# A change to a kernel

A Trainium2 kernel in Tile. Each change is traced through the code before it is run; then its result is given, and at the end why.

## The inputs

From the reference program:

~~~python
kernel_name = 'mk_conv_preact_d2_conv_nhwc768_6fa7ff'
def setup_inputs(seed: int = 0):
    np.random.seed(seed)
    _w = jnp.asarray
    def _rec_inputs():
        import jax
        import jax.numpy as jnp
        _gk = jax.random.key(seed)
        x = -0.0005963 + 1.001 * jax.random.normal(jax.random.fold_in(_gk, 1), (4, 32, 32, 768), jnp.float32)
        return x
    x = _rec_inputs()
    def _L0_conv_setup():
        import jax, jax.numpy as jnp
        import numpy as np
        NUM_HEADS = 12
        def _get_rel_pos(size: int, rel_pos: jnp.ndarray) -> jnp.ndarray:
            coords = jnp.arange(size)[:, None] - jnp.arange(size)[None, :] + (size - 1)
            return rel_pos[coords]
        key = jax.random.key(seed)
        ks = jax.random.split(key, 6)
        C = 768
        hd = C // NUM_HEADS
        H = W = 32
        x = jax.random.normal(ks[0], (4, H, W, C), dtype=jnp.float32)
        Wqkv = jax.random.normal(ks[1], (C, 3 * C), dtype=jnp.float32) * 0.02
        Wproj = jax.random.normal(ks[2], (C, C), dtype=jnp.float32) * 0.02
        bproj = jax.random.normal(ks[3], (C,), dtype=jnp.float32) * 0.02
        rel_pos_h = jax.random.normal(ks[4], (2 * H - 1, hd), dtype=jnp.float32) * 0.02
        rel_pos_w = jax.random.normal(ks[5], (2 * W - 1, hd), dtype=jnp.float32) * 0.02
        return {'x': x, 'Wqkv': Wqkv, 'Wproj': Wproj, 'bproj': bproj, 'rel_pos_h': rel_pos_h, 'rel_pos_w': rel_pos_w}
    _L0_conv_all = _L0_conv_setup()
    _L0_conv_in = {k: v for k, v in _L0_conv_all.items() if k in ('Wqkv', 'Wproj', 'bproj', 'rel_pos_h', 'rel_pos_w', )}
    del _L0_conv_all
    def _L1_conv_setup():
        import jax, jax.numpy as jnp
        import numpy as np
        NUM_HEADS = 12
        def _rel_index(size):
            return jnp.arange(size)[:, None] - jnp.arange(size)[None, :] + (size - 1)
        key = jax.random.key(seed)
        ks = jax.random.split(key, 7)
        B, H, W, C = (192, 14, 14, 768)
        d = C // NUM_HEADS
        L = 2 * 14 - 1
        return {'x': jax.random.normal(ks[0], (B, H, W, C), dtype=jnp.float32), 'qkv_w': jax.random.normal(ks[1], (3 * C, C), dtype=jnp.float32) * 0.02, 'qkv_b': jax.random.normal(ks[2], (3 * C,), dtype=jnp.float32) * 0.02, 'proj_w': jax.random.normal(ks[3], (C, C), dtype=jnp.float32) * 0.02, 'proj_b': jax.random.normal(ks[4], (C,), dtype=jnp.float32) * 0.02, 'rel_pos_h': jax.random.normal(ks[5], (L, d), dtype=jnp.float32) * 0.02, 'rel_pos_w': jax.random.normal(ks[6], (L, d), dtype=jnp.float32) * 0.02}
    _L1_conv_all = _L1_conv_setup()
    _L1_conv_in = {k: v for k, v in _L1_conv_all.items() if k in ('qkv_w', 'qkv_b', 'proj_w', 'proj_b', 'rel_pos_h', 'rel_pos_w', )}
    del _L1_conv_all
    return {
        "x": x,
        "L0_conv_Wqkv": _L0_conv_in["Wqkv"],
        "L0_conv_Wproj": _L0_conv_in["Wproj"],
        "L0_conv_bproj": _L0_conv_in["bproj"],
        "L0_conv_rel_pos_h": _L0_conv_in["rel_pos_h"],
        "L0_conv_rel_pos_w": _L0_conv_in["rel_pos_w"],
        "L1_conv_qkv_w": _L1_conv_in["qkv_w"],
        "L1_conv_qkv_b": _L1_conv_in["qkv_b"],
        "L1_conv_proj_w": _L1_conv_in["proj_w"],
        "L1_conv_proj_b": _L1_conv_in["proj_b"],
        "L1_conv_rel_pos_h": _L1_conv_in["rel_pos_h"],
        "L1_conv_rel_pos_w": _L1_conv_in["rel_pos_w"],
    }
~~~

## The kernel

This version passes the check below.

~~~python
from contextlib import ExitStack
import concourse.bass as bass
import concourse.tile as tile
from concourse import mybir
from concourse._compat import with_exitstack
FP = mybir.dt.float32
AF = mybir.ActivationFunctionType
ALU = mybir.AluOpType
ENGINES = {getattr(mybir.EngineType, e) for e in ("PE", "DVE", "Activation", "Pool", "SP")}
P = 128
B, HW, C = 4, 32, 768
S = HW * HW
NH, D = 12, 64
NC = C // P
NT = S // P
NG, GS = 32, C // 32
EPS = 1e-5
SCALE = D ** -0.5
HALF = 512
LAYERS = 2
NP = NH // 2
FULL = 2 * HW - 1
BIG = 3.0e38
NX, NY = 2 * NC, NC + NC // 2
TOP, LOW = slice(0, D), slice(D, P)
@with_exitstack
def attention_blocks(ctx: ExitStack, tc: tile.TileContext, a: dict, out: bass.AP):
    nc = tc.nc
    PSUM = bass.MemoryType.PSUM
    const = ctx.enter_context(tc.tile_pool(name="const", bufs=1))
    wpool = ctx.enter_context(tc.tile_pool(name="weights", bufs=1))
    wopool = ctx.enter_context(tc.tile_pool(name="wo", bufs=2))
    xpool = ctx.enter_context(tc.tile_pool(name="x", bufs=1))
    apool = ctx.enter_context(tc.tile_pool(name="attn", bufs=6))
    qkpool = ctx.enter_context(tc.tile_pool(name="qk", bufs=2))
    vpool = ctx.enter_context(tc.tile_pool(name="v", bufs=3))
    scpool = ctx.enter_context(tc.tile_pool(name="sc", bufs=6))
    tmppool = ctx.enter_context(tc.tile_pool(name="tmp", bufs=1))
    tbpool = ctx.enter_context(tc.tile_pool(name="tb", bufs=2))
    ptpool = ctx.enter_context(tc.tile_pool(name="pt", bufs=2))
    relpool = ctx.enter_context(tc.tile_pool(name="rel", bufs=2))
    iopool = ctx.enter_context(tc.tile_pool(name="io", bufs=4))
    small = ctx.enter_context(tc.tile_pool(name="small", bufs=4))
    dram = ctx.enter_context(tc.tile_pool(name="scratch", bufs=1, space=bass.MemoryType.DRAM))
    dram2 = ctx.enter_context(tc.tile_pool(name="scratch2", bufs=2, space=bass.MemoryType.DRAM))
    ps_s = ctx.enter_context(tc.tile_pool(name="ps_s", bufs=2, space=PSUM))
    ps_m = ctx.enter_context(tc.tile_pool(name="ps_m", bufs=2, space=PSUM))
    mid = [dram.tile([C, S], FP, tag=f"mid{b}", name=f"mid{b}") for b in range(B)]
    srcs = [[a["x"][b] for b in range(B)], mid]
    dsts = [mid, [out[b] for b in range(B)]]
    images = [(l, b) for l in range(LAYERS) for b in range(B)]
    NI = len(images)
    NPAIR = NI * NP
    w_of, wo_of = {}, {}
    tiles = [xpool.tile([P, HALF], FP, tag=f"x{k}", name=f"x{k}") for k in range(NX + NY)]
    x_of, y_of = {0: tiles[:NX]}, {0: tiles[NX:]}
    def make_room(im):
        x, y = x_of[im - 1], y_of[im - 1]
        x_of[im] = y[NC:] + x[:NC] + y[:3]
        y_of[im] = y[3:NC] + x[NC:]
    def load_x(im, c, i, to=None):
        l, b = images[im]
        to = x_of[im][i * NC + c] if to is None else to
        nc.sync.dma_start(
            out=to, in_=srcs[l][b][c * P : (c + 1) * P, i * HALF : (i + 1) * HALF]
        )
    def load_w(g, which):
        im, pair = divmod(g, NP)
        if which == 2:
            w = wpool.tile([P, NC, 2 * P], FP, tag="wv", name=f"wv_{g}")
            src = a[f"wv{images[im][0]}"][pair // 2]
        else:
            w = wpool.tile([P, NC, P], FP, tag=f"w{which}", name=f"w_{g}_{which}")
            src = a[f"wqk{images[im][0]}"][pair, which]
        w_of[g, which] = w
        nc.sync.dma_start(out=w, in_=src.rearrange("p (c o) -> p c o", c=NC))
    for c in range(NC):
        for i in range(2):
            load_x(0, c, i)
    for which in range(3):
        load_w(0, which)
    tabs = {}
    def load_table(l):
        tabs[l] = const.tile([P, 2, 2 * HW], FP, tag="tab", name=f"tab{l}")
        nc.gpsimd.memset(tabs[l], 0.0)
        for i, ax in enumerate("hw"):
            src = a[f"rel{ax}{l}"]
            nc.sync.dma_start(out=tabs[l][:, i, FULL - src.shape[1] : FULL], in_=src)
    def scale_table(l):
        tab = tabs[l]
        for i, ax in enumerate("hw"):
            n = a[f"rel{ax}{l}"].shape[1]
            if n < FULL:
                nc.gpsimd.tensor_copy(
                    tab[:, i, : FULL - n],
                    tab[:, i, FULL - n : FULL - n + 1].to_broadcast([P, FULL - n]),
                )
        nc.gpsimd.tensor_scalar(tab, tab, 1.0 / SCALE, None, ALU.mult)
        tabs[l] = tab.rearrange("p a r -> p (a r)")
    load_table(0)
    scale_table(0)
    bo = []
    for l in range(LAYERS):
        t = const.tile([P, NC], FP, tag=f"bo{l}", name=f"bo{l}")
        nc.sync.dma_start(out=t, in_=a[f"bo{l}"])
        bo.append(t)
    bqkv = const.tile([P, 3, NP], FP, tag="bqkv", name="bqkv")
    nc.sync.dma_start(out=bqkv, in_=a["bqkv1"].rearrange("p (k n) -> p k n", k=3))
    mv_of = {
        im: const.tile([P, NC, 2], FP, tag=f"mv{im}", name=f"mv_{im}") for im in range(NI)
    }
    half_stats = {}
    def stats(im, c, i, x):
        if i == 0:
            half_stats[im] = small.tile([P, 2, 6], FP, tag="st", name=f"st_{im}_{c}")
        st = half_stats[im]
        nc.vector.bn_stats(st[:, i, :], x)
        if i == 1:
            nc.vector.bn_aggr(mv_of[im][:, c, :], st.rearrange("p i s -> p (i s)"))
    def norm(im):
        per = dram2.tile([C, 2], FP, tag="per", name=f"per_{im}")
        back = dram2.tile([C, 2], FP, tag="back", name=f"back_{im}")
        g = small.tile([NG, 2, GS, 2], FP, tag="g", bufs=1, name=f"g_{im}")
        st = small.tile([NG, 2, 6], FP, tag="gst", bufs=1, name=f"gst_{im}")
        mv = small.tile([NG, 3, 2], FP, tag="gmv", bufs=1, name=f"gmv_{im}")
        nrm = small.tile([P, NC, 2], FP, tag="nrm", bufs=2, name=f"nrm_{im}")
        queue = nc.sync if im else nc.scalar
        def gather():
            queue.dma_start(out=per.rearrange("(c p) s -> p c s", p=P), in_=mv_of[im])
        def by_group():
            queue.dma_start(out=g[:, 0, :, :], in_=per.rearrange("(g k) s -> g k s", k=GS))
        def groups():
            for k in range(2):
                nc.vector.bn_stats(st[:, k, :], g[:, 0, :, k])
                nc.vector.bn_aggr(mv[:, k, :], st[:, k, :])
            nc.vector.tensor_scalar(mv[:, 2, 0:1], mv[:, 0, 1:2], mv[:, 1, 0:1], EPS, ALU.add, ALU.add)
            nc.scalar.activation(mv[:, 2, 1:2], mv[:, 2, 0:1], AF.Sqrt)
        def inverses():
            nc.vector.reciprocal(mv[:, 2, 0:1], mv[:, 2, 1:2])
            for k, x in enumerate((mv[:, 0, 0:1], mv[:, 2, 0:1])):
                nc.vector.tensor_copy(g[:, 1, :, k], x.to_broadcast([NG, GS]))
            queue.dma_start(out=back.rearrange("(g k) s -> g k s", k=GS), in_=g[:, 1, :, :])
        def spread():
            queue.dma_start(out=nrm, in_=back.rearrange("(c p) s -> p c s", p=P))
        def apply(c, i):
            x = x_of[im][i * NC + c]
            (nc.gpsimd if im else nc.vector).tensor_scalar(
                x, x, nrm[:, c, 0:1], nrm[:, c, 1:2], ALU.subtract, ALU.mult
            )
        return {1: gather, 2: by_group, 4: groups, 5: inverses, 7: spread}, apply
    qk_of, v_of, rel_of, t_of = {}, {}, {}, {}
    def plain(g):
        return g % NP == 0 or g == 1
    def add(to, t, x, bias=None):
        if bias is None:
            nc.vector.tensor_tensor(to, t, x, ALU.add)
        else:
            nc.vector.scalar_tensor_tensor(to, t, bias, x, ALU.add, ALU.add)
    def project_in(g, unit):
        im, pair = divmod(g, NP)
        xs, ys = x_of[im], y_of[im]
        if unit == 0:
            for which in range(2):
                tag = "qk"[which]
                qk_of[g, which] = qkpool.tile([P, S], FP, tag=tag, name=f"{tag}_{g}")
        if plain(g):
            which, i = divmod(unit, 2)
            w, x = w_of[g, which], xs[i * NC : (i + 1) * NC]
        else:
            w, x = (
                (w_of[g, 0], xs[:NC]), (w_of[g, 4], ys[NC:]),
                (w_of[g, 3], xs[NC:]), (w_of[g, 1], ys[:NC]),
            )[unit]
        t = ps_m.tile([P, 2, HALF], FP, tag="m", name=f"pj_{g}_{unit}")
        for c in range(len(x)):
            for a in range(2):
                rows = slice(a * D, (a + 1) * D)
                nc.tensor.matmul(
                    t[:, a, :], lhsT=w[rows, c, :], rhs=x[c][rows, :],
                    start=(c == 0), stop=(c == len(x) - 1),
                )
            if c < len(x) - 1:
                yield True
        by = lambda x: x.rearrange("p (m a) -> p a m", a=4)
        t = [by(t[:, a, :]) for a in range(2)]
        q = [by(qk_of[g, 0][:, i * HALF : (i + 1) * HALF]) for i in range(2)]
        k = qk_of[g, 1].rearrange("p (a m) -> p a m", a=4)
        k = [k[:, :, i * P : (i + 1) * P] for i in range(2)]
        bias = [None, None]
        if images[im][0]:
            bias = [bqkv[:, which, pair : pair + 1] for which in range(2)]
        if plain(g):
            to = k[i]
            if which == 0:
                to = qk_of[g, 0][:, i * HALF : (i + 1) * HALF].rearrange("p (m a) -> p m a", a=4)
                t = [x.rearrange("p a m -> p m a") for x in t]
            if images[im][0] == 0:
                nc.scalar.copy(to, t[0])
            else:
                nc.scalar.activation(to, t[0], AF.Identity, bias=bias[which])
            add(to, t[1], to)
        elif unit == 0:
            nc.scalar.copy(k[0], t[0])
            add(q[0], t[1], k[0], bias[0])
        elif unit == 1:
            add(k[0], t[0], k[0])
            add(k[0], t[1], k[0])
        elif unit == 2:
            add(k[1], t[0], k[0])
            add(q[1], t[1], k[1], bias[0])
        else:
            add(k[1], t[0], k[1], bias[1])
            add(k[0], t[0], k[0], bias[1])
            nc.vector.tensor_tensor(k[0], k[0], t[1], ALU.subtract)
        if unit in ((0, 1) if plain(g) else (0, 2)):
            (later if g else mid).append(lambda: positions(g, 1 if unit else 0))
        if g + 1 < NPAIR:
            if unit == (1 if plain(g) else 0):
                later.append(lambda: load_w(g + 1, 0))
            if unit == 3:
                early.append(lambda: load_w(g + 1, 1))
        yield True
    def sum_weights(g):
        w = w_of[g, 0], w_of[g, 1]
        w3 = w_of[g, 3] = wpool.tile([P, NC, P], FP, tag="w3", name=f"w_{g}_3")
        w4 = w_of[g, 4] = wpool.tile([P, NC // 2, P], FP, tag="w4", name=f"w_{g}_4")
        def first():
            nc.scalar.copy(w3[TOP], w[1][LOW])
        def second():
            nc.vector.tensor_tensor(w3[TOP], w3[TOP], w[1][TOP], ALU.add)
            nc.gpsimd.tensor_tensor(w3[LOW], w3[TOP], w[0][TOP], ALU.subtract)
            nc.vector.tensor_tensor(w4[TOP], w3[TOP, :3], w[0][TOP, :3], ALU.subtract)
            nc.vector.tensor_tensor(w4[LOW], w3[TOP, 3:], w[0][TOP, 3:], ALU.subtract)
            nc.gpsimd.tensor_tensor(w3[LOW], w[0][LOW], w3[LOW], ALU.subtract)
            nc.gpsimd.tensor_tensor(w[1][TOP], w[0][TOP], w[1][TOP], ALU.subtract)
        return first, second
    def sum_input(im, n):
        xs, ys = x_of[im], y_of[im]
        if n < NC:
            a, b, y, z = xs[n], xs[NC + n], ys[n], ys[NC + n % 3]
            nc.scalar.copy(y[LOW], b[TOP])
            nc.vector.tensor_tensor(y[TOP], b[LOW], y[LOW], ALU.subtract)
            if n < 3:
                nc.vector.tensor_tensor(z[TOP], y[TOP], a[TOP], ALU.add)
                nc.vector.tensor_tensor(y[LOW], y[TOP], a[TOP], ALU.add)
                nc.vector.tensor_tensor(y[LOW], y[LOW], a[LOW], ALU.subtract)
            else:
                nc.vector.tensor_tensor(z[LOW], y[TOP], a[TOP], ALU.add)
                nc.vector.tensor_tensor(y[LOW], z[LOW], a[LOW], ALU.subtract)
            return
        for c in range(3 * (n - NC), 3 * (n - NC) + 3):
            a, b = xs[c], xs[NC + c]
            (nc.gpsimd if c < 3 else nc.vector).tensor_tensor(b[TOP], b[TOP], a[TOP], ALU.subtract)
    def project_values(g, i):
        im, pair = divmod(g, NP)
        xs, w = x_of[im], w_of[g, 2]
        if i == 0:
            for h in range(2):
                v_of[g + h] = vpool.tile([P, NT, P], FP, tag="v", name=f"v_{g + h}")
        t = ps_m.tile([P, 2, 2, 2 * P], FP, tag="m", name=f"pv_{g}_{i}")
        for k in range(2):
            at = 2 * (i % 2) + k
            for c in range(NC):
                for a in range(2):
                    rows = slice(a * D, (a + 1) * D)
                    nc.tensor.matmul(
                        t[:, a, k, :],
                        lhsT=xs[i // 2 * NC + c][rows, at * P : (at + 1) * P], rhs=w[rows, c, :],
                        start=(c == 0), stop=(c == NC - 1),
                    )
                if c % 2 and (k, c) != (1, NC - 1):
                    yield True
        for h in range(2):
            to = v_of[g + h][:, 2 * i : 2 * i + 2, :]
            cols = slice(h * P, (h + 1) * P)
            part = v_of[g + h][:, 2 * i + 4 : 2 * i + 6, :] if i < 2 and g else to
            if i < 2 or g == 0:
                nc.scalar.copy(part, t[:, 0, :, cols])
            else:
                nc.vector.tensor_tensor(to, t[:, 0, :, cols], to, ALU.add)
            nc.vector.tensor_tensor(to, t[:, 1, :, cols], part, ALU.add)
        if i == 3 and g + 2 < NPAIR:
            later.append(lambda: load_w(g + 2, 2))
        yield True
    def positions(g, i):
        l = images[g // NP][0]
        q = qk_of[g, 0]
        if i == 0:
            t_of[g] = dram2.tile([S, 2 * P], FP, tag="tdr", name=f"tdr_{g}")
            rel_of[g] = relpool.tile([P, 2, 2, NT, HW], FP, tag="rel", name=f"rel_{g}")
        ps = ps_m.tile([P, 2, 4, P], FP, tag="m", name=f"tp_{g}_{i}")
        for j in range(4):
            for h in range(2):
                rows = slice(h * D, (h + 1) * D)
                at = 4 * i + j
                nc.tensor.matmul(
                    ps[:, h, j, :], lhsT=q[rows, at * P : (at + 1) * P], rhs=tabs[l][rows, :],
                    start=True, stop=True,
                )
        t = tmppool.tile([P, 4, 2, P], FP, tag="tmp", name=f"t_{g}_{i}")
        nc.scalar.copy(t, ps.rearrange("p h j r -> p j h r"))
        td = t_of[g]
        nc.scalar.dma_start(
            out=td[i * HALF : (i + 1) * HALF, :].rearrange("(j p) r -> p j r", p=P),
            in_=t.rearrange("p j h r -> p j (h r)"),
        )
        if i == 1:
            later.append(lambda: diagonals(g))
    def diagonals(g):
        td = t_of[g]
        for h in range(2):
            for ax in range(2):
                for y in range(4):
                    at = HW * y * 2 * P + h * P + HW - 1 + 2 * HW * ax - (y if ax == 0 else 0)
                    src = bass.AP(
                        td.tensor, td.offset + at,
                        [[2 * P - ax, HW], [P * 2 * P - (4 if ax == 0 else 0), NT], [1, HW]],
                    )
                    (nc.scalar if h and not g else nc.sync).dma_start(out=rel_of[g][32 * y : 32 * y + 32, h, ax, :, :], in_=src)
    sc_of, st_of, tb_of, pt_of, attn_of = {}, {}, {}, {}, {}
    def biases(g, n):
        rel = rel_of[g]
        for h in range(2):
            sc = scpool.tile([P, HW, HW], FP, tag="sc", name=f"sc_{g}_{n}_{h}")
            sc_of[g, n, h] = sc
            shape = [P, 4, 8, HW]
            nc.gpsimd.tensor_tensor(
                sc.rearrange("p (a k) (u l) -> p a l (k u)", a=4, l=8),
                rel[:, h, 0, n, :].unsqueeze(1).unsqueeze(2).to_broadcast(shape),
                rel[:, h, 1, n, :].rearrange("p (l a) -> p a l", a=4).unsqueeze(3).to_broadcast(shape),
                ALU.add,
            )
    def scores(g, n):
        q, k = qk_of[g, 0], qk_of[g, 1]
        ps = [ps_s.tile([P, S], FP, tag="s", name=f"s_{g}_{n}_{h}") for h in range(2)]
        for i in range(2):
            cols = slice(i * HALF, (i + 1) * HALF)
            for h in range(2):
                rows = slice(h * D, (h + 1) * D)
                nc.tensor.matmul(
                    ps[h][:, cols], lhsT=q[rows, n * P : (n + 1) * P], rhs=k[rows, cols],
                    start=True, stop=True,
                )
        scale = SCALE if g // NP < B else SCALE * SCALE
        st = small.tile([P, 3, 2], FP, tag="sm", name=f"sm_{g}_{n}")
        st_of[g, n] = st
        for h in range(2):
            sc = sc_of[g, n, h].rearrange("p k j -> p (k j)")
            nc.vector.tensor_tensor_reduce(
                out=sc, in0=ps[h], in1=sc, scale=-scale, scalar=BIG, op0=ALU.add, op1=ALU.min,
                accum_out=st[:, 0, h : h + 1],
            )
            nc.scalar.activation(
                sc, sc, AF.Exp, bias=st[:, 0, h : h + 1], scale=-1.0,
                accum_out=st[:, 1, h : h + 1],
            )
    def divide(g, n):
        st = st_of[g, n]
        nc.vector.reciprocal(st[:, 2, :], st[:, 1, :])
        for h in range(2):
            sc = sc_of[g, n, h].rearrange("p k j -> p (k j)")
            nc.gpsimd.tensor_scalar(sc, sc, st[:, 2, h : h + 1], 1.0, ALU.mult, ALU.mult)
    def turn(g, n):
        quarter, j = divmod(n, 2)
        for h in range(2):
            if j == 0:
                tb_of[h] = tbpool.tile([P, HW, 2, HW], FP, tag="tb", name=f"tb_{g}_{n}_{h}")
            tb = tb_of[h]
            nc.vector.transpose(tb[:, :, j, :], sc_of[g, n, h])
            if j == 1:
                td = dram2.tile([P, S * 2], FP, tag=f"td{h}", name=f"td_{g}_{n}_{h}")
                nc.sync.dma_start(out=td, in_=tb.rearrange("p k n i -> p (k n i)"))
                (behind if quarter % 2 else behind2).append(
                    lambda queue=None, h=h, td=td: read_back(g, quarter, h, td, queue)
                )
    def read_back(g, quarter, h, td, queue=None):
        pt = ptpool.tile([P, 4, NT, 2 * HW], FP, tag=f"pt{h}", name=f"pt_{g}_{quarter}_{h}")
        pt_of[g, quarter, h] = pt
        (queue or nc.sync).dma_start(
            out=pt.rearrange("p r k t -> p r (k t)"),
            in_=td.rearrange("(r j) (a t) -> (j a) r t", r=4, a=4),
        )
    def weigh(g, quarters):
        if quarters[0] == 0:
            attn_of[g] = apool.tile([P, S], FP, tag="attn", name=f"attn_{g}")
        n = len(quarters)
        av = ps_m.tile([P, S], FP, tag="m", name=f"av_{g}_{quarters[0]}")[:, : n * 2 * P]
        for at, quarter in enumerate(quarters):
            for k in range(NT):
                for h in range(2):
                    rows = slice(h * D, (h + 1) * D)
                    nc.tensor.matmul(
                        av[rows, at * 2 * P : (at + 1) * 2 * P], lhsT=v_of[g][:, k, rows],
                        rhs=pt_of[g, quarter, h][:, :, k, :], start=(k == 0), stop=(k == NT - 1),
                    )
        at = quarters[0] * 2 * P
        to = attn_of[g][:, at : at + n * 2 * P].rearrange("p (q n r i) -> p q r n i", q=n, n=2, r=4)
        av = av.rearrange("p (q r n i) -> p q r n i", q=n, n=2, r=4)
        im, pair = divmod(g, NP)
        if images[im][0] == 0:
            nc.vector.tensor_copy(to, av)
        else:
            for q in range(n):
                nc.vector.tensor_scalar(to[:, q], av[:, q], bqkv[:, 2, pair : pair + 1], None, ALU.add)
    def cuts(im):
        return [0, NC // 2, NC] if im + 1 < NI else [0, NC // 2, NC - 1, NC]
    parts = [
        (im, p, o, i) for im in range(NI) for p in range(2 if im + 1 < NI else 1)
        for o in range(NC) for i in range(2)
    ]
    place = {part: at for at, part in enumerate(parts)}
    part_of, res_of = {}, {}
    fetched = [0, 0]
    def fetch(upto):
        while fetched[0] <= min(upto, len(parts) - 1):
            im, p, o, i = parts[fetched[0]]
            c0, c1 = cuts(im)[p : p + 2]
            if i == 0:
                w = wopool.tile([P, NC // 2, P], FP, tag="wo", name=f"wo_{im}_{p}_{o}")
                nc.sync.dma_start(
                    out=w[:, : c1 - c0, :],
                    in_=a[f"wo{images[im][0]}"][o][:, c0 * P : c1 * P].rearrange(
                        "p (c o) -> p c o", o=P
                    ),
                )
                for c in range(c0, c1):
                    wo_of[im, o, c] = w[:, c - c0, :]
            fetched[0] += 1
        while fetched[1] <= min(upto, len(parts) - 1):
            im, p, o, i = parts[fetched[1]]
            l, b = images[im]
            if (p, o, i) == (0, 0, 0) and im + 1 < NI:
                part_of[im] = dram2.tile([C, S], FP, tag="part", name=f"part_{im}")
            if im + 1 < NI or 2 * o + i < 4:
                res = iopool.tile([P, HALF], FP, tag="res", name=f"res_{im}_{p}_{o}_{i}")
            else:
                res = (y_of[im][NC:] + x_of[im][:NC])[2 * o + i - 4]
            res_of[im, p, o, i] = res
            src = srcs[l][b] if p == 0 else part_of[im]
            nc.sync.dma_start(out=res, in_=src[o * P : (o + 1) * P, i * HALF : (i + 1) * HALF])
            fetched[1] += 1
    def fetch_last():
        l = images[NI - 1][0]
        src = a[f"wo{l}"].rearrange("o p (c k) -> c p o k", c=NC)
        for c in range(NC // 2, NC):
            w = wpool.tile([P, NC, P], FP, tag=("w0", "w1", "w3")[c - 3], name=f"w_last_{c}")
            nc.sync.dma_start(out=w, in_=src[c])
            for o in range(NC):
                wo_of[NI - 1, o, c] = w[:, o, :]
    def project_out(im, p, o, i):
        l, b = images[im]
        end = im + 1 == NI
        rows = slice(o * P, (o + 1) * P)
        cols = slice(i * HALF, (i + 1) * HALF)
        c0, c1 = cuts(im)[p : p + 2]
        t = ps_m.tile([P, S], FP, tag="m", name=f"o_{im}_{p}_{o}_{i}")[:, :HALF]
        for c in range(c0, c1):
            nc.tensor.matmul(
                t, lhsT=wo_of[im, o, c], rhs=attn_of[im * NP + c][:, cols],
                start=(c == c0), stop=(c == c1 - 1),
            )
            if c < c1 - 1:
                yield True
        to = res_of[im, 0 if end else p, o, i]
        if p == 0:
            res = res_of[im, p, o, i]
            nc.vector.scalar_tensor_tensor(to, t, bo[l][:, o : o + 1], res, ALU.add, ALU.add)
        else:
            nc.vector.tensor_tensor(to, t, to, ALU.add)
        if p == 1 and l + 1 < LAYERS:
            stats(im + B, o, i, to)
        dst = (part_of[im] if p == 0 and not end else dsts[l][b])[rows, cols]
        if not end:
            early.append(lambda: nc.sync.dma_start(out=dst, in_=to))
        elif p == 2:
            nc.sync.dma_start(out=dst, in_=to)
        if i == 1 and (im, p, o, i) in place:
            if end and o > 1:
                fetch(place[im, p, o, i] + 4)
            else:
                later.append(lambda: fetch(place[im, p, o, i] + 4))
        yield True
    early, mid, later, behind, behind2 = [], [], [], [], []
    def run(todo):
        while todo:
            todo.pop(0)()
    def prepare(g):
        todo = [
            (project_in(g, unit), NC // 2 if unit == 1 and not plain(g) else NC)
            for unit in range(4) if g < NPAIR
        ]
        if g % 2:
            return todo + [(project_values(g - 1, i), NC) for i in (2, 3)]
        return todo + [(project_values(g, i), NC) for i in (0, 1) if g < NPAIR]
    def put_out(im, p, groups):
        c0, c1 = cuts(im)[p : p + 2]
        return [(project_out(im, p, at // 2, at % 2), c1 - c0) for at in groups]
    def take(groups, n):
        while groups and n > 0:
            group, count = groups[0]
            if next(group, None) is None:
                groups.pop(0)
            else:
                groups[0] = (group, count - 1)
                n -= 1
        while groups and groups[0][1] == 0:
            for _ in groups.pop(0)[0]:
                pass
    with tc.manual_schedule(engines=ENGINES):
        for c in range(NC):
            for i in range(2):
                stats(0, c, i, x_of[0][i * NC + c])
        stages, apply = norm(0)
        for n in sorted(stages):
            stages[n]()
        for i in range(2):
            for c in range(NC):
                apply(c, i)
        todo = prepare(0)
        take(todo, 2 * NC)
        mid.pop(0)()
        take(todo, NC)
        mid.pop(0)()
        later.pop()()
        take(todo, 2 * NC)
        run(early)
        run(later)
        fetch(3)
        biases(0, 0)
        scores(0, 0)
        divide(0, 0)
        biases(0, 1)
        units = [(g, n) for g in range(NPAIR) for n in range(NT)]
        for at, (g, n) in enumerate(units):
            im, pair = divmod(g, NP)
            end = im + 1 == NI
            if n == 0:
                shares = [6, 6, 0, 6, 12, 6, 0, 12] if g + 1 >= NPAIR or plain(g + 1) else [9, 6, 0, 6, 6, 6, 0, 12]
                ins = (todo if at == 0 else []) + prepare(g + 1)
                if pair < 3:
                    if at == 0:
                        shares = [12, 6, 0, 6, 12, 6, 0, 0]
                    todo = ins + (put_out(im - 1, 1, range(4 * pair, 4 * pair + 4)) if im else [])
                elif pair < NP - 1:
                    todo = ins + put_out(im, 0, range(4 * pair - 12, 4 * pair - 8))
                    if pair == 3 and not end:
                        stages, apply = norm(im + 1)
                else:
                    todo = ins + put_out(im, 0, range(8, 12))
                    if end:
                        fetch_last()
                        todo += put_out(im, 1, range(12)) + put_out(im, 2, range(0, 12, 2))
                        shares = [6, 6, 0, 6, 6, 2, 0, 4]
            if pair == 4 and not end:
                if n == 0:
                    make_room(im + 1)
                for c in range(3 * n - 3, 3 * n) if 1 <= n <= 4 else ():
                    load_x(im + 1, c % NC, c // NC)
            if (im, pair) == (B - 1, 4) and n in (5, 7):
                (load_table if n == 5 else scale_table)(1)
            run(early)
            early, later = later, early
            if im + 1 < B and pair < 3 and n in (5, 7):
                c = 2 * pair + n // 7
                passing = tmppool.tile([P, S], FP, tag="tmp", name=f"x_{im + 1}_{c}")
                for i in range(2):
                    x = passing[:, i * HALF : (i + 1) * HALF]
                    load_x(im + 1, c, i, x)
                    later.append(lambda c=c, i=i, x=x: stats(im + 1, c, i, x))
            if at + 2 < len(units):
                biases(*units[at + 2])
            if at + 1 < len(units):
                scores(*units[at + 1])
            run(behind)
            behind, behind2 = behind2, behind
            if pair == 3 and n in stages and not end:
                stages[n]()
            share = shares[n]
            first = 3 if n == NT - 1 else 2 if end and pair == NP - 1 and n in (3, 4) else 0
            first = min(first, share)
            take(todo, first)
            share -= first
            turn(g, n)
            if at + 1 < len(units):
                divide(*units[at + 1])
            if pair == 4 and n in (6, 7) and not end:
                for c in range(4) if n == 6 else range(4, NX):
                    apply(c % NC, c // NC)
            if g + 2 < NPAIR and not plain(g + 2) and n in (6, 7):
                if n == 6:
                    sums = sum_weights(g + 2)
                sums[n - 6]()
            if pair == NP - 1 and not end:
                sum_input(im + 1, n)
            elif g == 0:
                sum_input(0, n)
            take(todo, share)
            if n == 6:
                weigh(g, (0, 1))
            elif n == 2 and g:
                weigh(g - 1, (2, 3))
        for read in behind:
            read(nc.scalar)
        take(todo, 12)
        for quarter in (2, 3):
            weigh(NPAIR - 1, (quarter,))
        todo = put_out(NI - 1, 2, range(1, 12, 2))
        take(todo, len(todo))
def kernel(
    x, L0_conv_Wqkv, L0_conv_Wproj, L0_conv_bproj, L0_conv_rel_pos_h, L0_conv_rel_pos_w,
    L1_conv_qkv_w, L1_conv_qkv_b, L1_conv_proj_w, L1_conv_proj_b, L1_conv_rel_pos_h,
    L1_conv_rel_pos_w,
):
    import concourse.bacc as bacc
    import numpy as np
    from concourse.bass_utils import run_bass_kernel_spmd
    def by_pair(w):
        w = w.reshape(NC, P, 3, NP, P)[:, :, :2]
        return w.transpose(3, 2, 1, 0, 4).reshape(NP, 2, P, NC * P)
    def by_two(w):
        w = w[:, 2 * C :].reshape(NC, P, NP // 2, 2 * P)
        return w.transpose(2, 1, 0, 3).reshape(NP // 2, P, NC * 2 * P)
    def by_output(w):
        return w.reshape(NC, P, NC, P).transpose(2, 1, 0, 3).reshape(NC, P, NC * P)
    def table(r):
        r = np.asarray(r)[::-1].T
        return np.concatenate([r, r], axis=0)
    arrays = {
        "x": np.asarray(x).reshape(B, S, C).transpose(0, 2, 1),
        "wqk0": by_pair(np.asarray(L0_conv_Wqkv)),
        "wqk1": by_pair(np.asarray(L1_conv_qkv_w).T),
        "wv0": by_two(np.asarray(L0_conv_Wqkv)),
        "wv1": by_two(np.asarray(L1_conv_qkv_w).T),
        "wo0": by_output(np.asarray(L0_conv_Wproj)),
        "wo1": by_output(np.asarray(L1_conv_proj_w).T),
        "bqkv1": np.asarray(L1_conv_qkv_b).reshape(3 * NP, P).T,
        "bo0": np.asarray(L0_conv_bproj).reshape(NC, P).T,
        "bo1": np.asarray(L1_conv_proj_b).reshape(NC, P).T,
        "relh0": table(L0_conv_rel_pos_h),
        "relw0": table(L0_conv_rel_pos_w),
        "relh1": table(L1_conv_rel_pos_h),
        "relw1": table(L1_conv_rel_pos_w),
    }
    arrays = {n: np.ascontiguousarray(v) for n, v in arrays.items()}
    nc = bacc.Bacc("TRN2", target_bir_lowering=False, num_devices=1)
    aps = {n: nc.dram_tensor(f"in_{n}", v.shape, FP, kind="ExternalInput").ap() for n, v in arrays.items()}
    out = nc.dram_tensor("out", (B, C, S), FP, kind="ExternalOutput").ap()
    with tile.TileContext(nc) as tc:
        attention_blocks(tc, aps, out)
    r = run_bass_kernel_spmd(nc, [{f"in_{n}": v for n, v in arrays.items()}], core_ids=[0])
    got = r.results[0]["out"]
    return np.ascontiguousarray(got.transpose(0, 2, 1)).reshape(B, HW, HW, C)
~~~

## The check

Each version is built for the chip and then run in the instruction-level simulator with its race detector on. The run must end, and the outputs must be finite and agree with the reference within bounds. A version can fail by a data race, a semaphore race, a deadlock, NaN or inf, wrong values, a read of memory that it has not written, or a refusal by the build. The simulator fills memory that was never written with NaN and refuses most reads of bytes that still belong to an earlier tile. Tile gives a tile its slot at its first write; tiles of one tag take their slots in the order in which the code first writes them, while other ready work may be reordered; a deadlock over slots is found when the kernel is built.

## Change 1, to the kernel above

~~~diff
--- before.py
+++ after.py
@@ -31,14 +31,13 @@
     wpool = ctx.enter_context(tc.tile_pool(name="weights", bufs=1))
     wopool = ctx.enter_context(tc.tile_pool(name="wo", bufs=2))
     xpool = ctx.enter_context(tc.tile_pool(name="x", bufs=1))
-    apool = ctx.enter_context(tc.tile_pool(name="attn", bufs=6))
+    apool = ctx.enter_context(tc.tile_pool(name="attn", bufs=11))
     qkpool = ctx.enter_context(tc.tile_pool(name="qk", bufs=2))
     vpool = ctx.enter_context(tc.tile_pool(name="v", bufs=3))
     scpool = ctx.enter_context(tc.tile_pool(name="sc", bufs=6))
-    tmppool = ctx.enter_context(tc.tile_pool(name="tmp", bufs=1))
-    tbpool = ctx.enter_context(tc.tile_pool(name="tb", bufs=2))
+    tbpool = ctx.enter_context(tc.tile_pool(name="tb", bufs=3))
     ptpool = ctx.enter_context(tc.tile_pool(name="pt", bufs=2))
-    relpool = ctx.enter_context(tc.tile_pool(name="rel", bufs=2))
+    relpool = ctx.enter_context(tc.tile_pool(name="rel", bufs=3))
     iopool = ctx.enter_context(tc.tile_pool(name="io", bufs=4))
     small = ctx.enter_context(tc.tile_pool(name="small", bufs=4))
     dram = ctx.enter_context(tc.tile_pool(name="scratch", bufs=1, space=bass.MemoryType.DRAM))
@@ -56,8 +55,10 @@
     x_of, y_of = {0: tiles[:NX]}, {0: tiles[NX:]}
     def make_room(im):
         x, y = x_of[im - 1], y_of[im - 1]
-        x_of[im] = y[NC:] + x[:NC] + y[:3]
+        x_of[im] = spare(im - 1) + y[:3]
         y_of[im] = y[3:NC] + x[NC:]
+    def spare(im):
+        return y_of[im][NC:] + x_of[im][:NC]
     def load_x(im, c, i, to=None):
         l, b = images[im]
         to = x_of[im][i * NC + c] if to is None else to
@@ -144,7 +145,7 @@
             queue.dma_start(out=nrm, in_=back.rearrange("(c p) s -> p c s", p=P))
         def apply(c, i):
             x = x_of[im][i * NC + c]
-            (nc.gpsimd if im else nc.vector).tensor_scalar(
+            nc.vector.tensor_scalar(
                 x, x, nrm[:, c, 0:1], nrm[:, c, 1:2], ALU.subtract, ALU.mult
             )
         return {1: gather, 2: by_group, 4: groups, 5: inverses, 7: spread}, apply
@@ -181,19 +182,21 @@
                 )
             if c < len(x) - 1:
                 yield True
-        by = lambda x: x.rearrange("p (m a) -> p a m", a=4)
-        t = [by(t[:, a, :]) for a in range(2)]
-        q = [by(qk_of[g, 0][:, i * HALF : (i + 1) * HALF]) for i in range(2)]
+        q = [
+            qk_of[g, 0][:, i * HALF : (i + 1) * HALF].rearrange("p (m a) -> p m a", a=4)
+            for i in range(2)
+        ]
         k = qk_of[g, 1].rearrange("p (a m) -> p a m", a=4)
         k = [k[:, :, i * P : (i + 1) * P] for i in range(2)]
+        u = [t[:, a, :].rearrange("p (m a) -> p m a", a=4) for a in range(2)]
+        t = [x.rearrange("p m a -> p a m") for x in u]
         bias = [None, None]
         if images[im][0]:
             bias = [bqkv[:, which, pair : pair + 1] for which in range(2)]
         if plain(g):
             to = k[i]
             if which == 0:
-                to = qk_of[g, 0][:, i * HALF : (i + 1) * HALF].rearrange("p (m a) -> p m a", a=4)
-                t = [x.rearrange("p a m -> p m a") for x in t]
+                to, t = q[i], u
             if images[im][0] == 0:
                 nc.scalar.copy(to, t[0])
             else:
@@ -201,13 +204,13 @@
             add(to, t[1], to)
         elif unit == 0:
             nc.scalar.copy(k[0], t[0])
-            add(q[0], t[1], k[0], bias[0])
+            add(q[0], u[1], k[0].rearrange("p a m -> p m a"), bias[0])
         elif unit == 1:
             add(k[0], t[0], k[0])
             add(k[0], t[1], k[0])
         elif unit == 2:
             add(k[1], t[0], k[0])
-            add(q[1], t[1], k[1], bias[0])
+            add(q[1], u[1], k[1].rearrange("p a m -> p m a"), bias[0])
         else:
             add(k[1], t[0], k[1], bias[1])
             add(k[0], t[0], k[0], bias[1])
@@ -227,30 +230,37 @@
         def first():
             nc.scalar.copy(w3[TOP], w[1][LOW])
         def second():
-            nc.vector.tensor_tensor(w3[TOP], w3[TOP], w[1][TOP], ALU.add)
+            nc.gpsimd.tensor_tensor(w3[TOP], w3[TOP], w[1][TOP], ALU.add)
             nc.gpsimd.tensor_tensor(w3[LOW], w3[TOP], w[0][TOP], ALU.subtract)
-            nc.vector.tensor_tensor(w4[TOP], w3[TOP, :3], w[0][TOP, :3], ALU.subtract)
-            nc.vector.tensor_tensor(w4[LOW], w3[TOP, 3:], w[0][TOP, 3:], ALU.subtract)
+            nc.scalar.copy(w4[TOP], w3[LOW, :3])
+            nc.scalar.copy(w4[LOW], w3[LOW, 3:])
             nc.gpsimd.tensor_tensor(w3[LOW], w[0][LOW], w3[LOW], ALU.subtract)
             nc.gpsimd.tensor_tensor(w[1][TOP], w[0][TOP], w[1][TOP], ALU.subtract)
         return first, second
     def sum_input(im, n):
         xs, ys = x_of[im], y_of[im]
-        if n < NC:
-            a, b, y, z = xs[n], xs[NC + n], ys[n], ys[NC + n % 3]
+        def of(c):
+            return (xs[c], xs[NC + c], ys[c], ys[NC + c % 3]) if 0 <= c < NC else 4 * [None]
+        a, b, y, z = of(n)
+        if a is not None:
             nc.scalar.copy(y[LOW], b[TOP])
-            nc.vector.tensor_tensor(y[TOP], b[LOW], y[LOW], ALU.subtract)
-            if n < 3:
-                nc.vector.tensor_tensor(z[TOP], y[TOP], a[TOP], ALU.add)
-                nc.vector.tensor_tensor(y[LOW], y[TOP], a[TOP], ALU.add)
-                nc.vector.tensor_tensor(y[LOW], y[LOW], a[LOW], ALU.subtract)
-            else:
-                nc.vector.tensor_tensor(z[LOW], y[TOP], a[TOP], ALU.add)
-                nc.vector.tensor_tensor(y[LOW], z[LOW], a[LOW], ALU.subtract)
-            return
-        for c in range(3 * (n - NC), 3 * (n - NC) + 3):
-            a, b = xs[c], xs[NC + c]
-            (nc.gpsimd if c < 3 else nc.vector).tensor_tensor(b[TOP], b[TOP], a[TOP], ALU.subtract)
+        a, b, y, z = of(n - 1)
+        if a is not None:
+            nc.gpsimd.tensor_tensor(y[TOP], b[LOW], y[LOW], ALU.subtract)
+        a, b, y, z = of(n - 2)
+        if a is not None:
+            half = TOP if n - 2 < 3 else LOW
+            nc.vector.tensor_tensor(z[half], y[TOP], a[TOP], ALU.add)
+            if n - 2 < 3:
+                nc.scalar.copy(y[LOW], z[TOP])
+        a, b, y, z = of(n - 3)
+        if a is not None:
+            nc.vector.tensor_tensor(y[LOW], (y if n - 3 < 3 else z)[LOW], a[LOW], ALU.subtract)
+        for c in range(3 * n - 18, 3 * n - 15) if n in (6, 7) else ():
+            a, b, y, z = of(c)
+            (nc.gpsimd if c in (0, 3, 4) else nc.vector).tensor_tensor(
+                b[TOP], b[TOP], a[TOP], ALU.subtract
+            )
     def project_values(g, i):
         im, pair = divmod(g, NP)
         xs, w = x_of[im], w_of[g, 2]
@@ -287,7 +297,6 @@
         q = qk_of[g, 0]
         if i == 0:
             t_of[g] = dram2.tile([S, 2 * P], FP, tag="tdr", name=f"tdr_{g}")
-            rel_of[g] = relpool.tile([P, 2, 2, NT, HW], FP, tag="rel", name=f"rel_{g}")
         ps = ps_m.tile([P, 2, 4, P], FP, tag="m", name=f"tp_{g}_{i}")
         for j in range(4):
             for h in range(2):
@@ -297,37 +306,49 @@
                     ps[:, h, j, :], lhsT=q[rows, at * P : (at + 1) * P], rhs=tabs[l][rows, :],
                     start=True, stop=True,
                 )
-        t = tmppool.tile([P, 4, 2, P], FP, tag="tmp", name=f"t_{g}_{i}")
-        nc.scalar.copy(t, ps.rearrange("p h j r -> p j h r"))
         td = t_of[g]
-        nc.scalar.dma_start(
-            out=td[i * HALF : (i + 1) * HALF, :].rearrange("(j p) r -> p j r", p=P),
-            in_=t.rearrange("p j h r -> p j (h r)"),
-        )
+        for k in range(2):
+            if g + 1 < NPAIR:
+                t = iopool.tile([P, 2, 2, P], FP, tag="res", name=f"t_{g}_{i}_{k}")
+            else:
+                t = spare(g // NP)[4 + 2 * i + k].rearrange("p (j h r) -> p j h r", j=2, h=2)
+            nc.scalar.copy(t, ps[:, :, 2 * k : 2 * k + 2, :].rearrange("p h j r -> p j h r"))
+            at = (2 * i + k) * 2 * P
+            nc.scalar.dma_start(
+                out=td[at : at + 2 * P, :].rearrange("(j p) r -> p j r", p=P),
+                in_=t.rearrange("p j h r -> p j (h r)"),
+            )
         if i == 1:
             later.append(lambda: diagonals(g))
     def diagonals(g):
         td = t_of[g]
-        for h in range(2):
-            for ax in range(2):
-                for y in range(4):
-                    at = HW * y * 2 * P + h * P + HW - 1 + 2 * HW * ax - (y if ax == 0 else 0)
-                    src = bass.AP(
-                        td.tensor, td.offset + at,
-                        [[2 * P - ax, HW], [P * 2 * P - (4 if ax == 0 else 0), NT], [1, HW]],
-                    )
-                    (nc.scalar if h and not g else nc.sync).dma_start(out=rel_of[g][32 * y : 32 * y + 32, h, ax, :, :], in_=src)
+        rel_of[g] = []
+        for half in range(2):
+            rel = relpool.tile([P, 2, 2, NT // 2, HW], FP, tag="rel", name=f"rel_{g}_{half}")
+            rel_of[g].append(rel)
+            for h in range(2):
+                for ax in range(2):
+                    for y in range(4):
+                        step = P * 2 * P - (4 if ax == 0 else 0)
+                        at = HW * y * 2 * P + h * P + HW - 1 + 2 * HW * ax - (y if ax == 0 else 0)
+                        src = bass.AP(
+                            td.tensor, td.offset + at + half * (NT // 2) * step,
+                            [[2 * P - ax, HW], [step, NT // 2], [1, HW]],
+                        )
+                        (nc.scalar if h and not g else nc.sync).dma_start(
+                            out=rel[32 * y : 32 * y + 32, h, ax, :, :], in_=src
+                        )
     sc_of, st_of, tb_of, pt_of, attn_of = {}, {}, {}, {}, {}
     def biases(g, n):
-        rel = rel_of[g]
+        rel, m = rel_of[g][n // 4], n % 4
         for h in range(2):
             sc = scpool.tile([P, HW, HW], FP, tag="sc", name=f"sc_{g}_{n}_{h}")
             sc_of[g, n, h] = sc
             shape = [P, 4, 8, HW]
             nc.gpsimd.tensor_tensor(
                 sc.rearrange("p (a k) (u l) -> p a l (k u)", a=4, l=8),
-                rel[:, h, 0, n, :].unsqueeze(1).unsqueeze(2).to_broadcast(shape),
-                rel[:, h, 1, n, :].rearrange("p (l a) -> p a l", a=4).unsqueeze(3).to_broadcast(shape),
+                rel[:, h, 0, m, :].unsqueeze(1).unsqueeze(2).to_broadcast(shape),
+                rel[:, h, 1, m, :].rearrange("p (l a) -> p a l", a=4).unsqueeze(3).to_broadcast(shape),
                 ALU.add,
             )
     def scores(g, n):
@@ -359,7 +380,10 @@
         nc.vector.reciprocal(st[:, 2, :], st[:, 1, :])
         for h in range(2):
             sc = sc_of[g, n, h].rearrange("p k j -> p (k j)")
-            nc.gpsimd.tensor_scalar(sc, sc, st[:, 2, h : h + 1], 1.0, ALU.mult, ALU.mult)
+            if h == 0:
+                nc.gpsimd.tensor_scalar(sc, sc, st[:, 2, h : h + 1], 1.0, ALU.mult, ALU.mult)
+            else:
+                nc.scalar.activation(sc, sc, AF.Copy, scale=st[:, 2, h : h + 1])
     def turn(g, n):
         quarter, j = divmod(n, 2)
         for h in range(2):
@@ -381,8 +405,9 @@
             in_=td.rearrange("(r j) (a t) -> (j a) r t", r=4, a=4),
         )
     def weigh(g, quarters):
-        if quarters[0] == 0:
-            attn_of[g] = apool.tile([P, S], FP, tag="attn", name=f"attn_{g}")
+        half, first = divmod(quarters[0], 2)
+        if first == 0:
+            attn_of[g, half] = apool.tile([P, HALF], FP, tag="attn", name=f"attn_{g}_{half}")
         n = len(quarters)
         av = ps_m.tile([P, S], FP, tag="m", name=f"av_{g}_{quarters[0]}")[:, : n * 2 * P]
         for at, quarter in enumerate(quarters):
@@ -393,8 +418,8 @@
                         av[rows, at * 2 * P : (at + 1) * 2 * P], lhsT=v_of[g][:, k, rows],
                         rhs=pt_of[g, quarter, h][:, :, k, :], start=(k == 0), stop=(k == NT - 1),
                     )
-        at = quarters[0] * 2 * P
-        to = attn_of[g][:, at : at + n * 2 * P].rearrange("p (q n r i) -> p q r n i", q=n, n=2, r=4)
+        at = first * 2 * P
+        to = attn_of[g, half][:, at : at + n * 2 * P].rearrange("p (q n r i) -> p q r n i", q=n, n=2, r=4)
         av = av.rearrange("p (q r n i) -> p q r n i", q=n, n=2, r=4)
         im, pair = divmod(g, NP)
         if images[im][0] == 0:
@@ -434,7 +459,7 @@
             if im + 1 < NI or 2 * o + i < 4:
                 res = iopool.tile([P, HALF], FP, tag="res", name=f"res_{im}_{p}_{o}_{i}")
             else:
-                res = (y_of[im][NC:] + x_of[im][:NC])[2 * o + i - 4]
+                res = spare(im)[2 * o + i - 4]
             res_of[im, p, o, i] = res
             src = srcs[l][b] if p == 0 else part_of[im]
             nc.sync.dma_start(out=res, in_=src[o * P : (o + 1) * P, i * HALF : (i + 1) * HALF])
@@ -456,7 +481,7 @@
         t = ps_m.tile([P, S], FP, tag="m", name=f"o_{im}_{p}_{o}_{i}")[:, :HALF]
         for c in range(c0, c1):
             nc.tensor.matmul(
-                t, lhsT=wo_of[im, o, c], rhs=attn_of[im * NP + c][:, cols],
+                t, lhsT=wo_of[im, o, c], rhs=attn_of[im * NP + c, i],
                 start=(c == c0), stop=(c == c1 - 1),
             )
             if c < c1 - 1:
@@ -477,8 +502,6 @@
         if i == 1 and (im, p, o, i) in place:
             if end and o > 1:
                 fetch(place[im, p, o, i] + 4)
-            else:
-                later.append(lambda: fetch(place[im, p, o, i] + 4))
         yield True
     early, mid, later, behind, behind2 = [], [], [], [], []
     def run(todo):
@@ -525,7 +548,6 @@
         take(todo, 2 * NC)
         run(early)
         run(later)
-        fetch(3)
         biases(0, 0)
         scores(0, 0)
         divide(0, 0)
@@ -560,13 +582,18 @@
                 (load_table if n == 5 else scale_table)(1)
             run(early)
             early, later = later, early
-            if im + 1 < B and pair < 3 and n in (5, 7):
-                c = 2 * pair + n // 7
-                passing = tmppool.tile([P, S], FP, tag="tmp", name=f"x_{im + 1}_{c}")
+            upto = 4 * (pair % 3) + 3
+            if n == 5 and (im, pair) >= (0, 3):
+                fetch(place[((im, 0) if pair >= 3 else (im - 1, 1)) + divmod(upto, 2)])
+            ask = [divmod(g + 3, NP)] if n == 1 else []
+            if im == 0 and pair < 3:
+                ask = [(0, 2 * pair + n // 4)] if n in (1, 4) else []
+            for im2, c in ask if im < B else ():
                 for i in range(2):
-                    x = passing[:, i * HALF : (i + 1) * HALF]
-                    load_x(im + 1, c, i, x)
-                    later.append(lambda c=c, i=i, x=x: stats(im + 1, c, i, x))
+                    if im2 + 1 < B:
+                        x = iopool.tile([P, HALF], FP, tag="res", name=f"x_{im2 + 1}_{c}_{i}")
+                        load_x(im2 + 1, c, i, x)
+                        later.append(lambda im=im2 + 1, c=c, i=i, x=x: stats(im, c, i, x))
             if at + 2 < len(units):
                 biases(*units[at + 2])
             if at + 1 < len(units):
@@ -583,8 +610,8 @@
             turn(g, n)
             if at + 1 < len(units):
                 divide(*units[at + 1])
-            if pair == 4 and n in (6, 7) and not end:
-                for c in range(4) if n == 6 else range(4, NX):
+            if pair == 4 and not end:
+                for c in {2: (0, 1), 4: (2, 3), 6: (4, 5, 6), 7: range(7, NX)}.get(n, ()):
                     apply(c % NC, c // NC)
             if g + 2 < NPAIR and not plain(g + 2) and n in (6, 7):
                 if n == 6:
@@ -592,8 +619,10 @@
                 sums[n - 6]()
             if pair == NP - 1 and not end:
                 sum_input(im + 1, n)
-            elif g == 0:
-                sum_input(0, n)
+            elif g == 0 or pair == 0 and n == 0:
+                sum_input(im, n if g == 0 else NT)
+            elif g == 1 and n == 0:
+                sum_input(0, NT)
             take(todo, share)
             if n == 6:
                 weigh(g, (0, 1))
~~~

### Trace

1. Hunks in order.
- Pools: `attn` 6 to 11, `tmp` removed, `tb` 2 to 3, `rel` 2 to 3.
- `make_room` uses a new helper `spare`.
- `apply` runs on VectorE.
- `project_in`: new views `u`, `t`, `q`.
- `sum_weights`: one add moves to GpSimd, and two `w4` writes become ScalarE copies.
- `sum_input` is staged over n = 0..8.
- `positions` stages through tag `res` or `spare`, and `diagonals` fills two half tiles of `rel`.
- `divide` uses `AF.Copy` for h = 1.
- `attn_of` is keyed by half.
- `fetch` moves to n == 5, and the prelude's `fetch(3)` goes.
- `passing` tiles come from `res`, `apply` is spread over n, and there is a trailing `sum_input` call.

2. Space. `attn` was 6·4096 = 24576 and is now 11·2048 = 22528, so −2048. `tmp` is −4096. `tb` is +8192. `rel` was 2·4096 and is now 3·2048, so −2048. The net is 0. Full sum now: weights 16896, wo 3072, x 43008, attn 22528, qk 16384, v 12288, sc 24576, tb 24576, pt 32768, rel 6144, io 8192 = 210432. Const and small, rounded to 32 B, add about 2176, giving 212608. The Trainium skill's SBUF page gives about 208 KiB usable = 212992. It fits.

3. `attn` slots. (g,0) is first written at n=6 of g, and (g,1) at n=2 of g+1. At pair 5 n=6 the live halves are pairs 0..4 (10) plus (5,0) = 11. The twelfth, (5,1), comes at n=2 of the next pair. Is (0,0) released? Its last reader is `project_out` p=0 group 10 in pair 5. That todo holds 24+12+12 = 48 steps, and the shares 6+6+0+6+12+6+0+12 = 48 drain it by n=7. Six halves are then free and cover (5,1),(0,0),(0,1),(1,0),(1,1),(2,0). The next, (2,1), is at pair 3 n=2, after p=1 groups have finished with c=3..5 in pairs 0..2. In the last image p=0 (12 steps) ends by n=1. The tail's `weigh(…, (2,))` gives divmod (1,0) and allocates; `(3,)` gives (1,1), no allocation, `at`=256. It closes.

4. Reads of (g,1) before it is written? p=0 in pair 3 reads c=2, half 1, written at pair 3 n=2; with shares [9,6,0,6,6,6,0,12] the first 33 steps are inputs, so put_out starts at n=7. p=1 in pair 0 also falls in n=7. The last image's p=1 steps start at n=3 and need (4,1) from n=2. The last p=2 odd groups follow both tail `weigh` calls. All are written.

5. Deferred lists. An item put on `later` at n runs at n+2; one on `early` runs at n+1. Unit 0 ends at n=0, so `positions(g+1,0)` runs at n=2. The unit carrying positions 1 ends at n=1, so it runs at n=3; its appended `diagonals` is swapped at once and runs at n=4. `biases(g+1,0)` is at n=6, so `rel_of[g+1]` exists. In the prelude, `later.pop()()` takes `diagonals(0)`, the last item appended, before `biases(0,0)`.

6. `rel`, three slots. At n=4, (g+1,0) takes the slot of (g−1,1), finished long before. (g+1,1) takes the slot of (g,0), last read by `biases(g,3)` at n=1. (g,1) stays live to n=5. The source offset for half 1 adds `half * (NT // 2) * step`, equal to four earlier steps, and `n // 4`, `n % 4` select the same row. Correct.

7. `res`, four slots. First trips: the prelude writes four `t_0_*`. g=0: x pair at n=1 with stats at n=3, t pair at n=2, t pair at n=3, x pair at n=4 with stats at n=6. Could the n=3 t tiles need x slots before stats? At n=1 the stats closures are appended before `take`, so they precede `positions` in the list. Middle trip (pair 3 on): x2 at n=1, t2, t2, then four res at n=5 over the t slots. Projections end at n=7, their stores run from `early` at the next n=0, and x2 comes at n=1. No cycle.

8. Last image. Four `res` tiles stay live to p=2. Positions(46) runs in pair 3 at n=2,3, before the n=5 fetch. Positions(47) takes `spare(7)[4..7]` = x[1..4], whose last reader is unit 0 of project_in(47) at n=0; values(46,2..3) read `xs[NC:]`. The pair 4 n=5 fetch fills spare 0..3. Are parts 8..11 fetched before pair 5 n=0, since the n=5 call is too late there? `if end and o > 1: fetch(place + 4)` at part 5 and part 7 fetches up to 9 and 11 in pair 4. Present.

9. `fetch` elsewhere. Pair 3 asks for index 3, pair 4 for 7, pair 5 for 11, and pairs 0..2 the same with (im−1,1). All keys exist, because only im=7 lacks p=1. Each call makes two `wo` tiles, whose predecessors were last read at the previous n=7.

10. Statistics. Image 1 gets c = 2·pair + n//4 = 0..5 in g=0..2, the last stats at g=2 n=6; `gather` is at g=3 n=1. Image 2 gets divmod(g+3,6) for g=3..8, before g=9 n=1. Image 3 gets g=9..14, before g=15. Later images take them from `project_out`. Complete.

11. `apply` covers 0,1 / 2,3 / 4,5,6 / 7..11. Loads at n=1..4 bring 0..2, 3..5, 6..8, 9..11, so each is loaded first, and `nrm` is filled at pair 3 n=7. Tiles 9..11 are y[:3], last read by unit 3 at n=3.

12. `sum_input`. For c=0: copy at n=0, y[TOP] at 1, z[TOP] and y[LOW]=z[TOP] at 2, minus a[LOW] at 3. The values equal the old ones. For c=5: z[LOW] at 7, y[LOW] at 8. The n=8 call is at the next n=0 (g=1 for image 0, pair 0 otherwise), ahead of `take(todo, share)`. Unit 1 there reads z only, and unit 3 reads ys at n=3. b[TOP] changes at n=6,7, after its last copy at n=5 and after the plain units and values(0,3), which ends at n=5. Both inputs of each VectorE op start in one quadrant.

13. `sum_weights`: w3[LOW] = w3[TOP]−w0[TOP] is exactly what w4 held before; the copies precede the overwrite of w3[LOW]. The Pool add now feeds a Pool read from other partitions. The Trainium skill's GPSIMD page demands a wait on the producer between such instructions; these are ordinary tile accesses outside any critical section, and Tile derives the waits from tracked RAW dependencies.

14. `project_in`: `u` is [p m a] and `t` its permutation; q, u and `k[0].rearrange("p a m -> p m a")` agree in shape 128×4. Equal values. `positions`: rows (2i+k)·256 + j·128 + p match tile 4i+2k+j.

15. `divide`: ScalarE takes a [128,1] pointer scale (Trainium skill, ScalarE page), Copy is a plain function, and the bias is left at its default. The reciprocal precedes it on VectorE, after both Exp sums. In order on both engines, no cycle. Builder handling of Copy with a pointer scale is the one point without a printed precedent.

16. Weighing. No fault was found. The riskiest new access is positions(47) writing x tiles in place, closed by unit 0 finishing at n=0 and `positions` running at n=2. Next is the shared `res` tag, closed by stats preceding positions and stores issued at n=0. The forecast is a pass.

Verdict before the run: it passes the check (chance of passing: 86 in 100).

### Result

The version passed the check. It also gave the right result on a Trainium2 chip.

## Why change 1 passed

A near version deadlocked:

~~~text
DeadlockException: Deadlock detected!
Tile t_47_0_0_24271 (needed by I-24272, InstTensorCopy from kernel.py::310) is waiting for a slot of tag 'res' of pool 'io' (bufs=4); all of that tag's slots are held by res_7_0_0_0_23994, res_7_0_0_1_23996, res_7_0_1_0_23998, res_7_0_1_1_24000.
Tile tp_47_1_24335 (needed by I-24336, InstMatmult from kernel.py::303) is waiting for a slot of tag 'm' of pool 'ps_m' (bufs=2); all of that tag's slots are held by av_45_2_24300, tp_47_0_24262.
If the tiles on a line above must be live at the same time, raise bufs= for their tag or give some of them another tag.
  line 672, in kernel: with tile.TileContext(nc) as tc:
~~~

From that version to this one:

~~~diff
--- before.py
+++ after.py
@@ -56,6 +56,8 @@
     def make_room(im):
         x, y = x_of[im - 1], y_of[im - 1]
-        x_of[im] = y[NC:] + x[:NC] + y[:3]
+        x_of[im] = spare(im - 1) + y[:3]
         y_of[im] = y[3:NC] + x[NC:]
+    def spare(im):
+        return y_of[im][NC:] + x_of[im][:NC]
     def load_x(im, c, i, to=None):
         l, b = images[im]
@@ -255,7 +257,7 @@
         if a is not None:
             nc.vector.tensor_tensor(y[LOW], (y if n - 3 < 3 else z)[LOW], a[LOW], ALU.subtract)
-        for c in range(2 * n - 10, 2 * n - 8) if 5 <= n < NT else ():
+        for c in range(3 * n - 18, 3 * n - 15) if n in (6, 7) else ():
             a, b, y, z = of(c)
-            (nc.vector if n < 7 and c % 2 else nc.gpsimd).tensor_tensor(
+            (nc.gpsimd if c in (0, 3, 4) else nc.vector).tensor_tensor(
                 b[TOP], b[TOP], a[TOP], ALU.subtract
             )
@@ -307,5 +309,8 @@
         td = t_of[g]
         for k in range(2):
-            t = iopool.tile([P, 2, 2, P], FP, tag="res", name=f"t_{g}_{i}_{k}")
+            if g + 1 < NPAIR:
+                t = iopool.tile([P, 2, 2, P], FP, tag="res", name=f"t_{g}_{i}_{k}")
+            else:
+                t = spare(g // NP)[4 + 2 * i + k].rearrange("p (j h r) -> p j h r", j=2, h=2)
             nc.scalar.copy(t, ps[:, :, 2 * k : 2 * k + 2, :].rearrange("p h j r -> p j h r"))
             at = (2 * i + k) * 2 * P
@@ -455,5 +460,5 @@
                 res = iopool.tile([P, HALF], FP, tag="res", name=f"res_{im}_{p}_{o}_{i}")
             else:
-                res = (y_of[im][NC:] + x_of[im][:NC])[2 * o + i - 4]
+                res = spare(im)[2 * o + i - 4]
             res_of[im, p, o, i] = res
             src = srcs[l][b] if p == 0 else part_of[im]
~~~

The tightest place is tag `res` (`bufs=4`) in the last image. At pair 3, n=5, `fetch` fills four slots with `res_7_0_0_0` to `res_7_0_1_1`. With `end`, `to = res_of[im, 0 if end else p, o, i]` adds p=0, 1 and 2 into them. They are stored only at `elif p == 2`, in the tail after pair 5. `positions(47, 0)` runs at pair 4, n=2, so any `res` tile there waits on later work.

The near version asked for one: `t_47_0_0_24271` waits while those four tiles hold all slots. Its PSUM source `tp_47_0_24262` therefore stays held, and `tp_47_1_24335` waits too. That `av_45_2_24300` is held as a result of the same stall is likely; the message does not say.

The passing line is `t = spare(g // NP)[4 + 2 * i + k]`, taken when `g + 1 < NPAIR` is false. It yields x[1] to x[4] of image 7. Their last matmul reads are in unit 0 of `project_in(47)`, finished at n=0 (share 9, unit 6). The four residuals that reuse them are fetched by parts 5 and 7, at n=7. The rule is the message's: tiles live together need their own slots. The lifetimes come from the code.

The trace in hindsight. The forecast was right, and step 8 decided it: four `res` tiles live to p=2, with positions(47) sent to `spare`.

Step 13 is false in "feeds a Pool read from other partitions". The add writes `w3[TOP]` and the next Pool instruction reads `w3[TOP]`; both start at partition 0, so each core reads what it wrote itself.

Step 9 is false in "Each call makes two `wo` tiles". In image 7, pair 5, the n=5 call asks for part 11, already fetched in pair 4, and makes none.

The space sum of step 2, 212608 bytes, recounts. Step 15 left `AF.Copy` with a pointer scale open; the build and the right result on the chip settle it.

To carry over. When staging tiles move into a tag shared with accumulators, list for the last iteration which of that tag's tiles stay live until the final store. If they fill `bufs`, check that the staging there uses other memory whose last reader has already been issued.
